# A change to a kernel

A Trainium2 kernel in raw Bass for eight cores. Each change is traced through the code before it is run; then its result is given, and at the end why.

## The inputs

From the reference program:

~~~python
kernel_name = 'mk_recurrent_d1_jaxref_2048_fd1d37'
def setup_inputs(seed: int = 0):
    np.random.seed(seed)
    _w = jnp.asarray
    def _L0_attn_setup():
        import jax, jax.numpy as jnp
        import numpy as np
        N_EMBD = 2048
        N_Q_HEAD = 16
        N_KV_HEADS = 4
        HEAD_SIZE = N_EMBD // N_Q_HEAD
        GROUP = N_Q_HEAD // N_KV_HEADS
        ROPE_BASE = 10000.0
        def apply_rope(x, seq_offset=0):
            B, H, T, D = x.shape
            half = D // 2
            inv_freq = 1.0 / ROPE_BASE ** (jnp.arange(0, half, dtype=jnp.float32) / half)
            pos = jnp.arange(seq_offset, seq_offset + T, dtype=jnp.float32)
            ang = pos[:, None] * inv_freq[None, :]
            cos = jnp.cos(ang)[None, None].astype(x.dtype)
            sin = jnp.sin(ang)[None, None].astype(x.dtype)
            x1, x2 = (x[..., :half], x[..., half:])
            return jnp.concatenate([x1 * cos - x2 * sin, x2 * cos + x1 * sin], axis=-1)
        key = jax.random.key(seed)
        k0, k1, k2, k3, k4 = jax.random.split(key, 5)
        B, T = (4, 2048)
        s = 1.0 / np.sqrt(N_EMBD)
        x = jax.random.normal(k0, (B, T, N_EMBD), dtype=jnp.float32)
        Wq = jax.random.normal(k1, (N_Q_HEAD * HEAD_SIZE, N_EMBD), dtype=jnp.float32) * s
        Wk = jax.random.normal(k2, (N_KV_HEADS * HEAD_SIZE, N_EMBD), dtype=jnp.float32) * s
        Wv = jax.random.normal(k3, (N_KV_HEADS * HEAD_SIZE, N_EMBD), dtype=jnp.float32) * s
        Wp = jax.random.normal(k4, (N_EMBD, N_Q_HEAD * HEAD_SIZE), dtype=jnp.float32) * s
        return {'x': x, 'Wq': Wq, 'Wk': Wk, 'Wv': Wv, 'Wp': Wp}
    _L0_attn_in = _L0_attn_setup()
    def _L0_ffn_setup():
        import jax, jax.numpy as jnp
        import numpy as np
        ZERO_POINT = 128.0
        def _dequant(wq, scale):
            return (wq.astype(jnp.float32) - ZERO_POINT) * scale[:, None]
        key = jax.random.key(seed)
        ks = jax.random.split(key, 7)
        H, I = (2048, 8192)
        B, S = (2, 2048)
        hidden_state = jax.random.normal(ks[0], (B, S, H), dtype=jnp.float32)
        gate_w = jax.random.randint(ks[1], (I, H), 0, 256, dtype=jnp.int32)
        up_w = jax.random.randint(ks[2], (I, H), 0, 256, dtype=jnp.int32)
        down_w = jax.random.randint(ks[3], (H, I), 0, 256, dtype=jnp.int32)
        gate_scale = jax.random.uniform(ks[4], (I,), dtype=jnp.float32) * 0.02
        up_scale = jax.random.uniform(ks[5], (I,), dtype=jnp.float32) * 0.02
        down_scale = jax.random.uniform(ks[6], (H,), dtype=jnp.float32) * 0.02
        return {'hidden_state': hidden_state, 'gate_w': gate_w, 'gate_scale': gate_scale, 'up_w': up_w, 'up_scale': up_scale, 'down_w': down_w, 'down_scale': down_scale}
    _L0_ffn_in = _L0_ffn_setup()
    _d = {
        "L0_attn_x": _L0_attn_in["x"],
        "L0_attn_Wq": _L0_attn_in["Wq"],
        "L0_attn_Wk": _L0_attn_in["Wk"],
        "L0_attn_Wv": _L0_attn_in["Wv"],
        "L0_attn_Wp": _L0_attn_in["Wp"],
        "L0_ffn_gate_w": _L0_ffn_in["gate_w"],
        "L0_ffn_gate_scale": _L0_ffn_in["gate_scale"],
        "L0_ffn_up_w": _L0_ffn_in["up_w"],
        "L0_ffn_up_scale": _L0_ffn_in["up_scale"],
        "L0_ffn_down_w": _L0_ffn_in["down_w"],
        "L0_ffn_down_scale": _L0_ffn_in["down_scale"],
    }
    _x0 = _d["L0_attn_x"]
    _d["L0_attn_x"] = jax.random.normal(jax.random.fold_in(jax.random.key(seed), 1), (8, 2048, 2048), dtype=_x0.dtype)
    del _x0
    return _d
~~~

## The kernel

This version passes the check below. Parts that the changes do not touch are left out, as marked.

~~~python
import numpy as np
from contextlib import ExitStack
import concourse.bass as bass
import concourse.mybir as mybir
from concourse.bass_utils import run_bass_kernel_spmd
from concourse.alu_op_type import AluOpType as OP
F32 = mybir.dt.float32
BF16 = mybir.dt.bfloat16
I32 = mybir.dt.int32
AF = mybir.ActivationFunctionType
AX = mybir.AxisListType.X
T = 2048
CD = 2048
FI = 8192
NT = 16
NCC = 16
NIC = 64
NU = 256
NP = NU // 2
SC = float(1.0 / np.sqrt(128.0))
KB = 1024
SEM_NAMES = (
    ["cst", "msk", "tab", "a_st", "a_mv", "a_sd", "a_rc", "a_mb", "a_xn", "a_tp", "a_ev",
     "kv_mm", "rp", "v_ev", "q_mm", "wv_ld", "prep", "t_sum", "kt_ld", "v_ld",
     "p1", "p2", "p3", "p4", "p5", "p6", "p7", "w_sub", "w_sum",
     "s1", "s5", "r", "q", "c22", "c12", "c21", "ga", "hh",
     "s_mm", "pv_mm", "mx", "nmin", "ex", "lsum", "rcl", "nrm", "y_ev",
     "h_t", "c_mm", "c_ev", "d_mm", "d_sub", "d_sum",
     "d_y1", "d_xa", "d_x1", "d_z1", "d_y2", "d_x2", "d_z2", "d_y3",
     "e_g", "e_sg", "e_o0", "e_o1"]
    + [f"xld{r}" for r in range(4)] + [f"wk_ld{r}" for r in range(4)]
    + [f"cos_ld{r}" for r in range(4)] + [f"q_st{r}" for r in range(4)]
    + [f"k_st{r}" for r in range(4)] + [f"v_st{r}" for r in range(4)]
    + [f"wq_ld{r}" for r in range(2)] + [f"w_ld{r}" for r in range(2)]
    + [f"qp_ld{r}" for r in range(2)] + [f"y_st{r}" for r in range(2)]
    + [f"yc_ld{r}" for r in range(4)]
    + [f"tr{r}" for r in range(4)] + [f"h_st{r}" for r in range(8)]
    + [f"wp_ld{r}" for r in range(8)] + [f"s_st{r}" for r in range(4)]
    + [f"tb_ld{r}" for r in range(11)] + [f"wd_ld{r}" for r in range(3)]
    + [f"xs_ld{r}" for r in range(6)] + [f"o_st{r}" for r in range(4)]
)
def unit(u):
    g, tt, h4 = u // 64, (u % 64) // 4, u % 4
    return g, tt, h4, 128 * (tt + 1)
def chunks(u):
    s = unit(u)[3]
    return [(0, s)] if s <= 1024 else [(0, 1024), (1024, s)]
CH0 = [0]
TWO0 = [0]
for _u in range(NU):
    CH0.append(CH0[-1] + len(chunks(_u)))
    TWO0.append(TWO0[-1] + (len(chunks(_u)) == 2))
NS = 128
F16 = mybir.dt.float16
YORD = [0, 1, 2, 3]
CJOBS = ([(cb, jc) for cb in range(4) for jc in YORD[0:2]]
         + [(cb, jc) for jc in YORD[2:4] for cb in range(4)]
         + [(cb, jc) for cq in range(1, 4) for jc in YORD for cb in range(4 * cq, 4 * cq + 4)])
CBANK = [5, 7, 6, 0, 1, 2, 3, 4]
def y_last(jc):
    return max(p for p in range(NP) if unit(2 * p)[1] // 4 == jc)
def step(n):
    return n // 4, n // 2, n % 2, n % 4 >= 2
def early(n):
    return [] if n in (32, 64, 96) else [2 * n]
def late(n):
    return [2 * n, 2 * n + 1] if n in (32, 64, 96) else [2 * n + 1]
def h_place(i):
    return ((0, 0), (1, 1), (0, 1), (1, 0))[i]
ND = 64
HBLK = {"T2": 0, "B11": 1, "T1": 2, "T3": 3, "B21": 4, "B22": 5, "T4": 6}
HSLOT = {"B11": 0, "B22": 1, "B21": 3, "T1": 0, "T3": 2, "T2": 1, "T4": 3}
NTB = 11
def dstep(d):
    return d // 32, (d // 8) % 4, d % 8
PARTS = {d: [] for d in range(ND + 1)}
for _i, _qs in enumerate([[0], [1, 2], [3], [4, 5], [6], [7], [], [], [8, 9], [10], [11, 12],
                          [13, 14], [15]]):
    PARTS[25 + _i] += [(0, _q) for _q in _qs]
for _i, _qs in enumerate([[0, 1], [2, 3], [4, 5], [6], [7, 8], [9, 10], [11, 12],
                          [13, 14, 15]]):
    PARTS[57 + _i] += [(1, _q) for _q in _qs]
def buf(half, q):
    if half == 0:
        return q % 2, q // 2 + 1
    return q % 6, q // 6 + 1 + (8 if q % 6 < 2 else 0)
def build_program():
    nc = bass.Bass("TRN2", target_bir_lowering=False)
    es = ExitStack()
    S = {n: es.enter_context(nc.semaphore(n)) for n in SEM_NAMES}
    def din(name, shape, dt):
        return nc.dram_tensor(name, shape, dt, kind="ExternalInput").ap()
    x_d = din("x", [T, CD], F32)
    xT_d = din("xT", [CD, T], F32)
    wk_d = din("wk", [4, 128, 2048], F32)
    wv_d = din("wv", [128, 8192], F32)
    wq_d = din("wq", [16, 128, 2048], F32)
    wp_d = din("wp", [16, 128, 2048], F32)
    gw_d = din("gw", [32, 128, 4096], I32)
    uw_d = din("uw", [32, 128, 4096], I32)
    dw_d = din("dw", [32, 128, 4096], I32)
    gs_d = din("gs", [128, 64], F32)
    us_d = din("us", [128, 64], F32)
    ds_d = din("ds", [128, 16], F32)
    cos_d = din("cost", [128, T], F32)
    sin_d = din("sint", [128, T], F32)
    idn_d = din("idn", [128, 128], BF16)
    idh_d = din("idh", [128, 128], F16)
    msk_d = din("msk", [128, 128], BF16)
    out_d = nc.dram_tensor("out", [CD, T], F32, kind="ExternalOutput").ap()
    h_scr = nc.dram_tensor("h_scr", [2, 4, 7, 128, 4096], BF16, kind="Internal").ap()
    s_scr = nc.dram_tensor("s_scr", [CD, T], BF16, kind="Internal").ap()
    k_scr = nc.dram_tensor("k_scr", [4, 128, T], BF16, kind="Internal").ap()
    v_scr = nc.dram_tensor("v_scr", [4, 128, NT, 128], BF16, kind="Internal").ap()
    q_scr = nc.dram_tensor("q_scr", [4, 128, NT, 4, 128], BF16, kind="Internal").ap()
    y_scr = nc.dram_tensor("y_scr", [4, 16, 128, 512], BF16, kind="Internal").ap()
    def small(name, cols, dt=F32):
        return es.enter_context(nc.sbuf_tensor(name, [128, cols], dt))
    idn = small("idn_s", 128, BF16)
    idh = small("idh_s", 128, F16)
    msk = small("msk_s", 128, BF16)
    gs_c = small("gs_c", 64)
    us_c = small("us_c", 64)
    ds_c = small("ds_c", 16)
    eps_c = small("eps_c", 1)
    zp_c = small("zp_c", 1)
    st = [small(f"st{r}", 24) for r in range(2)]
    mv = [small(f"mv{r}", 2) for r in range(4)]
    sd = [small(f"sd{r}", 1) for r in range(4)]
    rc = [small(f"rc{r}", 1) for r in range(4)]
    mb = [small(f"mb{r}", 1) for r in range(4)]
    nm2 = [small(f"nm2_{r}", 2) for r in range(4)]
    nm = [small(f"nm{r}", 1) for r in range(4)]
    ls2 = [small(f"ls2_{r}", 2) for r in range(4)]
    ls = [small(f"ls{r}", 1) for r in range(4)]
    rl = [small(f"rl{r}", 1) for r in range(4)]
    def at(name, kb, cols, dt):
        with ExitStack() as tmp:
            if kb:
                tmp.enter_context(nc.sbuf_tensor(f"pad_{name}", [128, int(kb * KB)],
                                                 mybir.dt.uint8))
            return tmp.enter_context(nc.sbuf_tensor(name, [128, cols], dt))
    def bank(name, b, n, dt=F32):
        with ExitStack() as tmp:
            if b:
                tmp.enter_context(nc.psum_tensor(f"pad_{name}", [128, 512 * b], F32))
            return tmp.enter_context(
                nc.psum_tensor(name, [128, (512 if dt == F32 else 1024) * n], dt))
    XC = [at(f"XC{c}", 16 * c, 8192, F16) for c in range(4)]
    wk = [at(f"wk{r}", 64 + 4 * r, 2048, BF16) for r in range(4)]
    wv = at("wv_t", 80, 8192, BF16)
    vst = [at(f"vst{r}", 96 + r, 512, BF16) for r in range(4)]
    cos_b = at("cos_b", 128, T, F32)
    sin_b = at("sin_b", 136, T, F32)
    t1 = [at(f"t1_{r}", 144 + 2 * r, 512, F32) for r in range(2)]
    t2 = [at(f"t2_{r}", 148 + 2 * r, 512, F32) for r in range(2)]
    wq = [at(f"wq{r}", 152 + 4 * r, 2048, BF16) for r in range(2)]
    xr = [at(f"xr{r}", 160 + 8 * r, CD, F32) for r in range(4)]
    xnb = [at(f"xnb{r}", 192 + 4 * r, CD, F16) for r in range(2)]
    qst = [at(f"qst{r}", 200 + r, 512, BF16) for r in range(4)]
    def halves(c):
        return XC[c][:, 0:4096], XC[c][:, 4096:8192]
    TB = [{f"T{i}": at(f"T{i}_{h}", 64 + 32 * h + 8 * (i - 1), 4096, F16)[:]
           for i in range(1, 5)} for h in range(2)]
    for h in range(2):
        TB[h]["B11"], TB[h]["B21"] = halves(2 * h)
        TB[h]["B12"], TB[h]["B22"] = halves(2 * h + 1)
    raw = [at(f"raw{r}", (160, 16)[r], 4096, F16) for r in range(2)]
    ws = [at(f"ws{r}", (168, 48)[r], 4096, F16) for r in range(2)]
    E = [at(f"E{r}", 128 + 4 * r, T, BF16) for r in range(2)]
    PT = at("PT", 136, 16 * 256, BF16)
    ga = [at(f"ga{r}", 144 + 2 * r, 512, F32) for r in range(8)]
    KT = at("KT", 176, T, BF16)
    V = at("V", 180, NT * 128, BF16)
# ... lines 175 to 184 left out
    YC = [at(f"YC{c}", (64, 80, 32, 96)[YORD.index(c)], 8192, BF16) for c in range(4)]
    TR = [at(f"TR{r}", (0, 8, 16, 24, 48, 56, 112, 120, 196, 32, 40)[r], 4096, BF16)
          for r in range(NTB)]
    wd = [at(f"wd{r}", (128, 176, 160)[r], 4096, F16) for r in range(3)]
    wz = [at(f"wz{r}", (136, 168)[r], 4096, F16) for r in range(2)]
    acc = [at(f"acc{r}", 64 + 4 * r if r < 12 else 144 + 4 * (r - 12), 1024, F32)
           for r in range(16)]
    sv = [at(f"sv{r}", (184, 186, 12, 20, 28, 52)[r], 1024, BF16) for r in range(6)]
    xs = [at(f"xs{r}", (188, 192, 8, 16, 24, 48)[r], 1024, F32) for r in range(6)]
    tp = [bank(f"tp{r}", 2 * r, 2, F16) for r in range(2)]
    jb = [bank(f"jb{r}", 4 + r, 1) for r in range(4)]
    sc = [bank(f"sc{r}", 2 * r, 2) for r in range(2)]
# ... lines 197 to 201 left out
    DY = [bank(f"DY{r}", (5, 0)[r], 1) for r in range(2)]
    DX = [bank(f"DX{r}", (7, 1)[r], 1) for r in range(2)]
    DZ = [bank(f"DZ{r}", (6, 2)[r], 1) for r in range(2)]
    def xcol(cc, t0, n):
        return XC[t0 // 512][:, cc * 512 + t0 % 512:cc * 512 + t0 % 512 + n]
    def y_col(hd, jc):
        return YC[jc][:, hd * 512:hd * 512 + 512]
    def sync_program(e):
        for tt in range(NT):
# ... lines 211 to 230 left out
        for n in range(NS):
            if n % 2 == 0 and n // 2 + 1 < 64:
                load_qp(e, n // 2 + 1)
            if n >= 1:
                if n >= 2 and late(n - 1)[0] != 2 * n - 1:
                    transpose_p(e, 2 * n - 2)
                transpose_p(e, 2 * n - 1)
            if n in (32, 64, 96):
                load_kt(e, n // 32)
            if n >= 2:
                store_y(e, n - 2)
            if n >= 1 and step(n - 1)[3]:
                for blk in ("B11", "B22", "B21"):
                    store_h(e, n - 1, blk)
            if n >= 5 and n % 4 in (1, 2):
                for blk in ("T1", "T3", "T2", "T4"):
                    store_h(e, n - 3, blk)
# ... lines 248 to 265 left out
        for r in range(8):
            e.wait_ge(S[f"h_st{r}"], 16 * (32 if r % 4 == 2 else 64))
        e.wait_ge(S["c_mm"], 16)
        for b in range(9):
# ... lines 270 to 276 left out
    def load_tb(e, b):
        ph = b // 7
        e.dma_start(TR[b % NTB][:], h_scr[ph // 4, ph % 4, b % 7]
                    ).then_inc(S[f"tb_ld{b % NTB}"], 16)
    def load_qp(e, b):
        g, tt = b // 16, b % 16
        if b >= 2:
            e.wait_ge(S["s_mm"], CH0[4 * (b - 1)])
        if b == 0:
            for r in range(4):
                e.wait_ge(S[f"q_st{r}"], 16 * 16)
        e.dma_start(qp[b % 2][:].rearrange("p (h t) -> p h t", h=4), q_scr[g, :, tt, :, :]
                    ).then_inc(S[f"qp_ld{b % 2}"], 16)
    def load_kt(e, g):
        if g:
            e.wait_ge(S["s_mm"], CH0[64 * g])
        e.dma_start(KT[:], k_scr[g]).then_inc(S["kt_ld"], 16)
    def load_v(e, g):
        if g:
            e.wait_ge(S["pv_mm"], 32 * g)
        e.dma_start(V[:], v_scr[g].rearrange("p b d -> p (b d)")).then_inc(S["v_ld"], 16)
    def transpose_p(e, u):
        g, tt, h4, s = unit(u)
        p = u // 2
        e.wait_ge(S["nrm"], u + 1)
        if p >= 1:
            e.wait_ge(S["pv_mm"], p)
        e.dma_start_transpose(
            PT[:].rearrange("p (b c) -> p b c", b=16)[
                :, 0:tt + 1, (u % 2) * 128:(u % 2) * 128 + 128],
            E[u % 2][:, 0:s]).then_inc(S[f"tr{u % 4}"], 16)
    def store_y(e, p):
        g, tt, h4, s = unit(2 * p)
        e.wait_ge(S["y_ev"], p + 1)
        e.dma_start(y_scr[tt // 4, 4 * g + h4:4 * g + h4 + 2, :,
                          (tt % 4) * 128:(tt % 4) * 128 + 128].rearrange("h p t -> p h t"),
                    ys[p % 2][:].rearrange("p (h t) -> p h t", h=2)
                    ).then_inc(S[f"y_st{p % 2}"], 16)
    def load_yc(e, jc):
        e.wait_ge(S["y_st0"], 16 * (y_last(jc) // 2 + 1))
        e.wait_ge(S["y_st1"], 16 * (y_last(jc) // 2 + 1))
        e.dma_start(YC[jc][:].rearrange("p (h t) -> p h t", h=16),
                    y_scr[jc].rearrange("h p t -> p h t")
                    ).then_inc(S[f"yc_ld{jc}"], 16)
    def store_h(e, n, blk):
        k2, mt, half, up = step(n)
        b, i = 2 * k2 + half, HSLOT[blk]
        if blk[0] == "B":
            e.wait_ge(S["hh"], 4 * b + i + 1)
        else:
            e.wait_ge(S["h_t"], 4 * b + ("T1", "T3", "T2", "T4").index(blk) + 1)
        kk = k2 % 8
        e.dma_start(h_scr[half, k2 // 8, HBLK[blk], :, kk * 512:kk * 512 + 512],
                    hs[4 * half + i][:]).then_inc(S[f"h_st{4 * half + i}"], 16)
    def gpsimd_program(e):
# ... lines 332 to 346 left out
        for n in range(NS):
            if n % 2 == 0 and n // 2 + 1 < 64:
                if n == 0:
                    e.wait_ge(S["q_mm"], 64)
                    e.wait_ge(S["t_sum"], 8)
                else:
                    e.wait_ge(S["p4"], n)
                load_w(e, n // 2 + 1)
            if n == 126:
                e.wait_ge(S["p4"], 126)
                load_wp(e, 0)
                load_wp(e, 1)
            e.wait_ge(S["s5"], n + 1)
            e.wait_ge(S["q"], n + 1)
            e.tensor_tensor(qq[:], qq[:], s5[:], OP.add).then_inc(S["c22"], 1)
            if n == 127:
                load_wp(e, 2)
        load_wp(e, 3)
        e.wait_ge(S["hh"], 4 * 64)
        e.wait_ge(S["c_mm"], 8)
        for cb in range(4, 8):
            load_wp(e, cb)
        e.wait_ge(S["pv_mm"], NP)
        load_wd(e, 0)
        e.wait_ge(S["c_mm"], 16)
        for cb in range(8, 12):
            load_wp(e, cb)
        load_wd(e, 1)
        e.wait_ge(S["c_mm"], 32)
        for cb in range(12, 16):
            load_wp(e, cb)
        e.wait_ge(S["c_mm"], 48)
        load_wd(e, 2)
        for d in range(ND):
            if 1 <= d and d + 2 < ND:
                e.wait_ge(S["d_mm"], 7 * d)
                load_wd(e, d + 2)
            if d == 24:
                load_xs(e, 0, 0)
                load_xs(e, 0, 1)
            if d == 56:
                for q in range(6):
                    load_xs(e, 1, q)
            for part in PARTS[d]:
                pool_part(e, *part)
        for part in PARTS[ND]:
            pool_part(e, *part)
        for r in range(4):
            e.wait_ge(S[f"o_st{r}"], 16 * 8)
    def pool_part(e, half, q):
        if on_pool(half, q):
            add_x(e, half, q)
        q += 6 if half else 2
        if q < 16:
            load_xs(e, half, q)
    def load_wd(e, d):
        e.dma_start(wd[d % 3][:], dw_d[d % 32]).then_inc(S[f"wd_ld{d % 3}"], 16)
    def part_done(e, g):
        e.wait_ge(S[f"e_o{g % 2}"], g // 2 + 1)
    def load_xs(e, half, q):
        r = buf(half, q)[0]
        if half == 0 and q >= 2:
            part_done(e, q - 2)
        elif half == 0:
            for i in range(4):
                e.wait_ge(S[f"s_st{i}"], 16 * 16)
        elif q < 6:
            part_done(e, 14)
            part_done(e, 15)
            e.wait_ge(S["d_mm"], 7 * 56)
        else:
            part_done(e, 16 + q - 6)
        e.dma_start(xs[r][:], xT_d[q * 128:(q + 1) * 128, half * 1024:(half + 1) * 1024]
                    ).then_inc(S[f"xs_ld{r}"], 16)
        e.dma_start(sv[r][:], s_scr[q * 128:(q + 1) * 128, half * 1024:(half + 1) * 1024]
                    ).then_inc(S[f"xs_ld{r}"], 16)
    def on_pool(half, q):
        return half == 1 and q % 2 == 1
    def add_x(e, half, q):
        g = 16 * half + q
        e.wait_ge(S["e_sg"], g + 1)
        e.tensor_tensor(acc[q][:], acc[q][:], xs[buf(half, q)[0]][:], OP.add
                        ).then_inc(S[f"e_o{g % 2}"], 1)
    def load_wq(e, h):
        if h >= 2:
            e.wait_ge(S["q_mm"], 4 * (h - 1))
        e.dma_start(wq[h % 2][:], wq_d[h]).then_inc(S[f"wq_ld{h % 2}"], 16)
    def load_wp(e, cb):
        e.dma_start(wp[cb % 8][:], wp_d[cb]).then_inc(S[f"wp_ld{cb % 8}"], 16)
    def load_w(e, mt):
        e.dma_start(raw[mt % 2][:], (uw_d if mt % 2 else gw_d)[mt // 2]
                    ).then_inc(S[f"w_ld{mt % 2}"], 16)
    def t_sum(e, i, dst, x, y):
        if i > 1:
            e.wait_ge(S["t_sum"], i - 1)
        e.tensor_tensor(dst, x, y, OP.subtract).then_inc(S["t_sum"], 1)
    def t_sums(e, i):
        a = TB[i // 5]
        if i % 4 == 1:
            t_sum(e, i, a["T1"], a["B12"], a["B11"])
            t_sum(e, i + 1, a["T2"], a["B22"], a["T1"])
        else:
            t_sum(e, i, a["T3"], a["B22"], a["B12"])
            t_sum(e, i + 1, a["T4"], a["B21"], a["T2"])
    def ln_head(e, tt):
        e.wait_ge(S[f"xld{tt % 4}"], 16 * (tt // 4 + 1))
        if tt >= 2:
            e.wait_ge(S["a_mv"], tt - 1)
        for q in range(4):
            e.bn_stats(st[tt % 2][:, 6 * q:6 * q + 6],
                       xr[tt % 4][:, 512 * q:512 * q + 512]).then_inc(S["a_st"], 1)
        e.wait_ge(S["a_st"], 4 * tt + 4)
        if tt >= 4:
            e.wait_ge(S["a_sd"], tt - 3)
            e.wait_ge(S["a_mb"], tt - 3)
        e.bn_aggr(mv[tt % 4][:], st[tt % 2][:]).then_inc(S["a_mv"], 1)
    def ln_tail(e, tt):
        e.wait_ge(S["a_sd"], tt + 1)
        if tt >= 4:
            e.wait_ge(S["a_xn"], tt - 3)
        e.reciprocal(rc[tt % 4][:], sd[tt % 4][:]).then_inc(S["a_rc"], 1)
        e.wait_ge(S["a_rc"], tt + 1)
        e.scalar_tensor_tensor(mb[tt % 4][:], mv[tt % 4][:, 0:1], -1.0, rc[tt % 4][:],
                               OP.mult, OP.mult).then_inc(S["a_mb"], 1)
# ... lines 471 to 484 left out
    def w_sub(e, mt):
        e.wait_ge(S[f"w_ld{mt % 2}"], 16 * (mt // 2 + 1))
        e.tensor_scalar(raw[mt % 2][:], raw[mt % 2][:], -128.0, None, OP.add
                        ).then_inc(S["w_sub"], 1)
    def w_sums(e, mt, first):
# ... lines 490 to 493 left out
        if first:
# ... lines 495 to 498 left out
            e.tensor_tensor(z2, z1, a11, OP.subtract).then_inc(S["w_sum"], 1)
        else:
            e.tensor_tensor(z3, a11, a21, OP.subtract).then_inc(S["w_sum"], 1)
            e.wait_ge(S["w_sum"], 4 * mt + 2)
            e.tensor_tensor(z4, a12, z2, OP.subtract).then_inc(S["w_sum"], 1)
    def row_max(e, u):
# ... lines 505 to 507 left out
        for i, (a, b) in enumerate(ch):
            e.wait_ge(S["s_mm"], CH0[u] + i + 1)
            dst = nm[u % 4][:] if len(ch) == 1 else nm2[u % 4][:, i:i + 1]
            e.tensor_reduce(dst, sc[(CH0[u] + i) % 2][:, 0:b - a], AX, OP.max,
                            negate=True).then_inc(S["mx"], 1)
# ... lines 513 to 516 left out
    def normalise(e, u):
        ch, s = chunks(u), unit(u)[3]
        e.wait_ge(S["ex"], CH0[u + 1])
        if len(ch) == 2:
# ... lines 521 to 523 left out
            e.reciprocal(rl[u % 4][:], ls[u % 4][:]).then_inc(S["rcl"], 1)
        else:
            e.reciprocal(rl[u % 4][:], ls2[u % 4][:, 0:1]).then_inc(S["rcl"], 1)
        e.wait_ge(S["rcl"], u + 1)
        e.tensor_scalar(E[u % 2][:, 0:s], E[u % 2][:, 0:s], rl[u % 4][:], None,
                        OP.mult).then_inc(S["nrm"], 1)
    def h_part(e, n, i, src):
        k2, mt, half, up = step(n)
        b, k = 2 * k2 + half, 2 * k2 + h_place(i)[0]
        e.wait_ge(S["ga"], 4 * b + i + 1)
        if k2 >= 1:
            e.wait_ge(S[f"h_st{4 * half + i}"], 16 * k2 * (1 if i == 2 else 2))
        e.scalar_tensor_tensor(hs[4 * half + i][:], src[:], us_c[:, k:k + 1], ga[4 * half + i][:],
                               OP.mult, OP.mult).then_inc(S["hh"], 1)
# ... lines 538 to 552 left out
    def piece_read(e, n, i):
        k2, mt, half, up = step(n)
        e.wait_ge(S["hh" if up else "ga"], 4 * (2 * k2 + half) + i + 1)
    def vector_program(e):
        e.memset(zp_c[:], -128.0).then_inc(S["prep"], 1)
# ... lines 558 to 572 left out
        for q in range(64):
            e.wait_ge(S["q_mm"], q + 1)
            if q >= 4:
                e.wait_ge(S[f"q_st{q % 4}"], 16 * (q // 4))
            else:
                e.wait_ge(S[f"k_st{q}"], 64)
            rope(e, 16 + q, jb[q % 4], q % 4, qst[q % 4][:], SC)
# ... lines 580 to 591 left out
        for n in range(NS):
            k2, mt, half, up = step(n)
            more = mt + 1 < 64
            if n >= 4 and n % 4 < 2:
                h_diffs(e, n - 2)
            e.wait_ge(S["p6"], n + 1)
# ... lines 598 to 603 left out
                    normalise(e, u)
            for u in early(n):
                row_max(e, u)
            e.wait_ge(S["p7"], n + 1)
            if n >= 1:
                piece_read(e, n - 1, 1)
            e.tensor_tensor(qq[:], Y_ps[:], s1[n % 2][:], OP.add).then_inc(S["q"], 1)
            if up:
                e.wait_ge(S["p2"], n + 1)
                h_part(e, n, 0, X_ps)
            if half and more:
                w_sums(e, mt + 1, True)
            for u in early(n):
                normalise(e, u)
            e.wait_ge(S["p3"], n + 1)
            e.wait_ge(S["r"], n + 1)
            e.tensor_tensor(rr[:], Z_ps[:], rr[:], OP.add).then_inc(S["c12"], 1)
            if up:
                e.wait_ge(S["c22"], n + 1)
                h_part(e, n, 1, qq)
            e.wait_ge(S["p4"], n + 1)
            e.tensor_tensor(s1[n % 2][:], Y_ps[:], s1[n % 2][:], OP.add
                            ).then_inc(S["c21"], 1)
            if up:
                e.wait_ge(S["c12"], n + 1)
                h_part(e, n, 2, rr)
            if more:
                if half:
                    w_sums(e, mt + 1, False)
                else:
                    w_sub(e, mt + 1)
            if n == NS - 1:
                h_diffs(e, n - 1)
            for u in late(n):
                row_max(e, u)
            if up:
                e.wait_ge(S["c21"], n + 1)
                h_part(e, n, 3, s1[n % 2])
        normalise(e, 2 * NS - 1)
        h_diffs(e, NS - 1)
        for j, (cb, jc) in enumerate(CJOBS):
            e.wait_ge(S["c_mm"], j + 1)
            if j >= 4:
                e.wait_ge(S[f"s_st{j % 4}"], 16 * (j // 4))
            e.tensor_copy(sst[j % 4][:], c_ps[CBANK[j % 8]][:]).then_inc(S["c_ev"], 1)
            if j == 60:
                d_sums(e, 0, True)
                d_sums(e, 0, False)
        for d in range(ND):
            half, ph, rp = dstep(d)
            c1, c2 = acc[2 * rp], acc[2 * rp + 1]
            y, x, z = DY[d % 2], DX[d % 2], DZ[d % 2]
            if ph:
                e.wait_ge(S["d_mm"], 7 * d + 1)
                e.wait_ge(S["d_z2"], d - 7)
                e.tensor_tensor(c1[:, 512:1024], y[:], c1[:, 512:1024], OP.add
                                ).then_inc(S["d_y1"], 1)
            e.wait_ge(S["d_mm"], 7 * d + 2)
            e.wait_ge(S["d_y1"], d + 1)
            if ph == 0:
                e.wait_ge(S["d_x1"], d + 1)
            e.tensor_tensor(c1[:, 512:1024], x[:], c1[:, 512:1024], OP.add
                            ).then_inc(S["d_xa"], 1)
            if ph:
                e.wait_ge(S["d_y2"], d - 7)
                e.wait_ge(S["d_y3"], d - 7)
                e.tensor_tensor(c2[:].rearrange("p (b t) -> p b t", b=2),
                                x[:, None, :].to_broadcast([128, 2, 512]),
                                c2[:].rearrange("p (b t) -> p b t", b=2), OP.add
                                ).then_inc(S["d_x1"], 1)
            e.wait_ge(S["d_mm"], 7 * d + 3)
            e.wait_ge(S["d_x1"], d + 1)
            e.tensor_tensor(c2[:, 512:1024], z[:], c2[:, 512:1024], OP.add
                            ).then_inc(S["d_z1"], 1)
            e.wait_ge(S["d_mm"], 7 * d + 4)
            e.wait_ge(S["d_z1"], d + 1)
            e.tensor_tensor(c2[:, 512:1024], y[:], c2[:, 512:1024], OP.add
                            ).then_inc(S["d_y2"], 1)
            if d + 1 < ND:
                d_sums(e, d + 1, True)
            if ph:
                e.wait_ge(S["d_mm"], 7 * d + 5)
                e.wait_ge(S["d_x2"], d - 7)
                e.tensor_tensor(c1[:, 0:512], x[:], c1[:, 0:512], OP.add
                                ).then_inc(S["d_x2"], 1)
            if d + 1 < ND:
                d_sums(e, d + 1, False)
            e.wait_ge(S["d_mm"], 7 * d + 6)
            e.wait_ge(S["d_xa"], d + 1)
            e.tensor_tensor(c1[:, 512:1024], z[:], c1[:, 512:1024], OP.add
                            ).then_inc(S["d_z2"], 1)
            e.wait_ge(S["d_mm"], 7 * d + 7)
            e.wait_ge(S["d_x1"], d + 1)
            e.tensor_tensor(c2[:, 0:512], y[:], c2[:, 0:512], OP.add
                            ).then_inc(S["d_y3"], 1)
            for part in PARTS[d]:
                combine(e, *part)
        for part in PARTS[ND]:
            combine(e, *part)
    def d_sums(e, d, first):
        w, z = wd[d % 3], wz[d % 2]
        a11, a12, a21, a22 = (w[:, i * 1024:i * 1024 + 1024] for i in range(4))
        z1, z2, z3, z4 = (z[:, i * 1024:i * 1024 + 1024] for i in range(4))
        e.wait_ge(S["d_sub"], d + 1)
        if first:
            if d >= 2:
                e.wait_ge(S["d_mm"], 7 * (d - 2) + 6)
            elif d == 1:
                e.wait_ge(S["c_mm"], 64)
            e.tensor_tensor(z1, a21, a22, OP.add).then_inc(S["d_sum"], 1)
            e.wait_ge(S["d_sum"], 4 * d + 1)
            e.tensor_tensor(z2, z1, a11, OP.subtract).then_inc(S["d_sum"], 1)
        else:
            e.tensor_tensor(z3, a11, a21, OP.subtract).then_inc(S["d_sum"], 1)
            e.wait_ge(S["d_sum"], 4 * d + 2)
            e.tensor_tensor(z4, a12, z2, OP.subtract).then_inc(S["d_sum"], 1)
    def combine(e, half, q):
        g = 16 * half + q
        e.wait_ge(S["e_g"], g + 1)
        r, n = buf(half, q)
        e.wait_ge(S[f"xs_ld{r}"], 32 * n)
        e.tensor_tensor(acc[q][:], acc[q][:], sv[r][:], OP.mult
                        ).then_inc(S["e_sg"], 1)
        if not on_pool(half, q):
            add_x(e, half, q)
    def ln_sqrt(e, tt):
        e.wait_ge(S["a_mv"], tt + 1)
        if tt >= 4:
            e.wait_ge(S["a_rc"], tt - 3)
        e.activation(sd[tt % 4][:], mv[tt % 4][:, 1:2], AF.Sqrt, bias=eps_c[:], scale=1.0
                     ).then_inc(S["a_sd"], 1)
    def ln_apply(e, tt):
        e.wait_ge(S["a_mb"], tt + 1)
        if tt >= 2:
            e.wait_ge(S["a_tp"], tt - 1)
        e.activation(xnb[tt % 2][:], xr[tt % 4][:], AF.Identity, bias=mb[tt % 4][:],
                     scale=rc[tt % 4][:]).then_inc(S["a_xn"], 1)
    def xnT_evict(e, tt):
        e.wait_ge(S["a_tp"], tt + 1)
        e.activation(XC[tt // 4][:].rearrange("p (c t) -> p c t", c=NCC)[
                         :, :, (tt % 4) * 128:(tt % 4 + 1) * 128],
                     tp[tt % 2][:].rearrange("p (c t) -> p c t", c=NCC),
                     AF.Identity).then_inc(S["a_ev"], 1)
    def v_evict(e, tt):
        c, i = tt // 4, tt % 4
        e.wait_ge(S["kv_mm"], 8 * c + 4 + i + 1)
        if c >= 1:
            e.wait_ge(S[f"v_st{i}"], 16 * c)
        e.activation(vst[i][:], jb[i][:], AF.Identity).then_inc(S["v_ev"], 1)
    def kv_store(e, c, i):
        e.wait_ge(S["rp"], 4 * (4 * c + i + 1))
        e.dma_start(k_scr[i, :, c * 512:c * 512 + 512], qst[i][:]
                    ).then_inc(S[f"k_st{i}"], 16)
        e.wait_ge(S["v_ev"], 4 * c + i + 1)
        e.dma_start(v_scr[:, :, 4 * c + i, :].rearrange("g p d -> p g d"),
                    vst[i][:].rearrange("p (g d) -> p g d", g=4)
                    ).then_inc(S[f"v_st{i}"], 16)
    def cos_load(e, c):
        e.dma_start(cos_b[:, c * 512:c * 512 + 512], cos_d[:, c * 512:c * 512 + 512]
                    ).then_inc(S[f"cos_ld{c}"], 16)
        e.dma_start(sin_b[:, c * 512:c * 512 + 512], sin_d[:, c * 512:c * 512 + 512]
                    ).then_inc(S[f"cos_ld{c}"], 16)
    def y_evict(e, p):
        e.wait_ge(S["pv_mm"], p + 1)
        if p >= 2:
            e.wait_ge(S[f"y_st{p % 2}"], 16 * (p // 2))
        e.activation(ys[p % 2][:], o_ps[:, 0:256], AF.Identity).then_inc(S["y_ev"], 1)
    def exps(e, u):
# ... lines 772 to 776 left out
        if len(ch) == 1:
            e.wait_ge(S["mx"], CH0[u + 1])
        else:
            e.wait_ge(S["nmin"], TWO0[u + 1])
        for i, (a, b) in enumerate(ch):
# ... lines 782 to 784 left out
    def gate_part(e, n, i, src):
        k2, mt, half, up = step(n)
        if k2 >= 1:
            e.wait_ge(S["hh"], 4 * (2 * (k2 - 1) + half) + i + 1)
        k = 2 * k2 + h_place(i)[0]
        e.activation(ga[4 * half + i][:], src[:], AF.Silu, scale=gs_c[:, k:k + 1]
                     ).then_inc(S["ga"], 1)
    def scalar_program(e):
# ... lines 793 to 836 left out
        for n in range(NS):
            k2, mt, half, up = step(n)
            e.wait_ge(S["p1"], n + 1)
            if n >= 2:
                piece_read(e, n - 2, 3)
            e.activation(s1[n % 2][:], X_ps[:], AF.Identity).then_inc(S["s1"], 1)
            if n >= 1:
                for u in late(n - 1):
                    exps(e, u)
            e.wait_ge(S["p5"], n + 1)
            if n >= 1:
                e.wait_ge(S["c22"], n)
            e.activation(s5[:], Z_ps[:], AF.Identity).then_inc(S["s5"], 1)
            if n == 126:
                e.wait_ge(S["p6"], 127)
                load_yc(e, YORD[0])
            if n == 127:
                e.wait_ge(S["p4"], 127)
                load_yc(e, YORD[1])
            for u in early(n):
                exps(e, u)
            if not up:
                e.wait_ge(S["p2"], n + 1)
                gate_part(e, n, 0, X_ps)
                e.wait_ge(S["c22"], n + 1)
                gate_part(e, n, 1, qq)
                e.wait_ge(S["c12"], n + 1)
                gate_part(e, n, 2, rr)
            if n >= 1:
                y_evict(e, n - 1)
            if not up:
                e.wait_ge(S["c21"], n + 1)
                gate_part(e, n, 3, s1[n % 2])
        exps(e, 2 * NS - 1)
        y_evict(e, NP - 1)
        for j, (cb, jc) in enumerate(CJOBS):
            e.wait_ge(S["c_ev"], j + 1)
            e.dma_start(s_scr[cb * 128:(cb + 1) * 128, jc * 512:(jc + 1) * 512],
                        sst[j % 4][:]).then_inc(S[f"s_st{j % 4}"], 16)
            if j == 48:
                sub_d(e, 0)
        for d in range(ND):
            half, ph, rp = dstep(d)
            c1, c2 = acc[2 * rp], acc[2 * rp + 1]
            y, x = DY[d % 2], DX[d % 2]
            if ph == 0:
                e.wait_ge(S["d_mm"], 7 * d + 1)
                if half:
                    e.wait_ge(S[f"o_st{2 * rp % 4}"], 16 * (2 * rp // 4 + 1))
                e.activation(c1[:, 512:1024], y[:], AF.Identity).then_inc(S["d_y1"], 1)
                e.wait_ge(S["d_mm"], 7 * d + 2)
                if half:
                    e.wait_ge(S[f"o_st{(2 * rp + 1) % 4}"], 16 * ((2 * rp + 1) // 4 + 1))
                e.activation(c2[:].rearrange("p (b t) -> p b t", b=2),
                             x[:, None, :].to_broadcast([128, 2, 512]), AF.Identity
                             ).then_inc(S["d_x1"], 1)
            if d >= 1 and dstep(d - 1)[1] == 3:
                silus(e, d - 1)
            if d + 1 < ND:
                sub_d(e, d + 1)
            if ph == 0:
                e.wait_ge(S["d_mm"], 7 * d + 5)
                e.activation(c1[:, 0:512], x[:], AF.Identity).then_inc(S["d_x2"], 1)
            if d >= 1:
                for part in PARTS[d - 1]:
                    out_store(e, *part)
        silus(e, ND - 1)
        for part in PARTS[ND - 1] + PARTS[ND]:
            out_store(e, *part)
    def sub_d(e, d):
        e.wait_ge(S[f"wd_ld{d % 3}"], 16 * (d // 3 + 1))
        e.activation(wd[d % 3][:], wd[d % 3][:], AF.Identity, bias=zp_c[:], scale=1.0
                     ).then_inc(S["d_sub"], 1)
    def silus(e, d):
        half, ph, rp = dstep(d)
        for i, done in ((0, ("d_x2", "d_z2")), (1, ("d_y2", "d_y3"))):
            q = 2 * rp + i
            for sem in done:
                e.wait_ge(S[sem], d + 1)
            e.activation(acc[q][:], acc[q][:], AF.Silu, scale=ds_c[:, q:q + 1]
                         ).then_inc(S["e_g"], 1)
    def out_store(e, half, q):
        g = 16 * half + q
        part_done(e, g)
        if g >= 4:
            e.wait_ge(S[f"o_st{g % 4}"], 16 * (g // 4))
        e.dma_start(out_d[q * 128:(q + 1) * 128, half * 1024:(half + 1) * 1024], acc[q][:]
                    ).then_inc(S[f"o_st{g % 4}"], 16)
    def x_transposes(e, tt):
        e.wait_ge(S["a_xn"], tt + 1)
        if tt >= 2:
            e.wait_ge(S["a_ev"], tt - 1)
        for cc in range(NCC):
            i = e.transpose(tp[tt % 2][:, cc * 128:(cc + 1) * 128],
                            xnb[tt % 2][:, cc * 128:(cc + 1) * 128], idh[:])
        i.then_inc(S["a_tp"], 1)
    def rows_job(e, dst, w, jc, done):
        for cc in range(NCC):
            i = e.matmul(dst[:], w[:, cc * 128:(cc + 1) * 128], xcol(cc, jc * 512, 512),
                         start=(cc == 0), stop=(cc == NCC - 1))
        i.then_inc(done, 1)
    def k_job(e, c, hk):
        if hk == 0:
            e.wait_ge(S["a_ev"], 4 * c + 4)
        if c == 0:
            e.wait_ge(S[f"wk_ld{hk}"], 16)
        else:
            e.wait_ge(S["v_ev"], 4 * (c - 1) + hk + 1)
        rows_job(e, jb[hk], wk[hk], c, S["kv_mm"])
    def v_job(e, c, i):
        tt = 4 * c + i
        if tt == 0:
            e.wait_ge(S["wv_ld"], 64)
        e.wait_ge(S["rp"], 4 * tt + 3)
        for cc in range(NCC):
            m = e.matmul(jb[i][:], xcol(cc, tt * 128, 128), wv[:, cc * 512:(cc + 1) * 512],
                         start=(cc == 0), stop=(cc == NCC - 1))
        m.then_inc(S["kv_mm"], 1)
    def product(e, ps, w, blk, x, first, done):
        for cc in range(8):
            i = e.matmul(ps[:], w[:, blk * 1024 + cc * 128:blk * 1024 + cc * 128 + 128],
                         x[:, cc * 512:cc * 512 + 512],
                         start=(first and cc == 0), stop=(cc == 7), skip_group_check=True)
        i.then_inc(done, 1)
    def scores(e, u):
        g, tt, h4, s = unit(u)
        if u % 64 == 0:
            e.wait_ge(S["kt_ld"], 16 * (g + 1))
        if u % 4 == 0:
# ... lines 966 to 993 left out
    def proj_job(e, j):
# ... lines 995 to 1006 left out
        elif j <= 6:
            e.wait_ge(S["ex"], CH0[NU])
        else:
            e.wait_ge(S["y_ev"], NP)
        for hd in range(NCC):
# ... lines 1012 to 1014 left out
    def down_product(e, d, ps, w, blk, h, first):
        tb = 7 * (d // 8) + HBLK[h]
        if d % 8 == 0:
            e.wait_ge(S[f"tb_ld{tb % NTB}"], 16 * (tb // NTB + 1))
        for kk in range(8):
            i = e.matmul(ps[:], w[:, blk * 1024 + kk * 128:blk * 1024 + kk * 128 + 128],
                         TR[tb % NTB][:, kk * 512:kk * 512 + 512],
                         start=(first and kk == 0), stop=(kk == 7), skip_group_check=True)
        i.then_inc(S["d_mm"], 1)
    def bank_free(e, d, sem, b):
        if d >= 2:
            e.wait_ge(S[sem], d - 1)
        else:
            e.wait_ge(S["c_ev"], 57 + 3 * d + b)
    def tensor_program(e):
# ... lines 1030 to 1032 left out
        for c in range(4):
            for hk in range(4):
                k_job(e, c, hk)
                if c < 3 and hk in (0, 2):
                    x_transposes(e, 4 * c + 4 + hk // 2)
            for i in range(4):
                v_job(e, c, i)
                if c < 3 and i in (0, 2):
                    x_transposes(e, 4 * c + 6 + i // 2)
        for q in range(64):
# ... lines 1043 to 1045 left out
            if q < 4:
                e.wait_ge(S["v_ev"], 12 + q + 1)
            else:
                e.wait_ge(S["rp"], 4 * (16 + q - 4) + 3)
            rows_job(e, jb[q % 4], wq[h % 2], jc, S["q_mm"])
# ... lines 1051 to 1082 left out
        for j in range(64):
            if j == 3:
                pv(e, NP - 1)
            proj_job(e, j)
        for d in range(ND):
            w, z = wd[d % 3], wz[d % 2]
            y, x, zp = DY[d % 2], DX[d % 2], DZ[d % 2]
            e.wait_ge(S["d_sum"], 4 * d + 2)
            bank_free(e, d, "d_y3", 0)
            down_product(e, d, y, z, 1, "T2", True)
            bank_free(e, d, "d_x2", 1)
            down_product(e, d, x, w, 0, "B11", True)
            bank_free(e, d, "d_z2", 2)
            down_product(e, d, zp, z, 0, "T1", True)
            e.wait_ge(S["d_sum"], 4 * d + 3)
            e.wait_ge(S["d_y1"], d + 1)
            down_product(e, d, y, z, 2, "T3", False)
            e.wait_ge(S["d_xa"], d + 1)
            e.wait_ge(S["d_x1"], d + 1)
            down_product(e, d, x, w, 1, "B21", False)
            e.wait_ge(S["d_sum"], 4 * d + 4)
# ... lines 1104 to 1109 left out
        def _(e):
            sync_program(e)
        @block.gpsimd
        def _(e):
            gpsimd_program(e)
        @block.vector
        def _(e):
            vector_program(e)
        @block.scalar
        def _(e):
            scalar_program(e)
        @block.tensor
        def _(e):
            tensor_program(e)
    es.close()
    return nc
def _consts():
    import ml_dtypes
# ... lines 1128 to 1134 left out
    msk = np.where(jj > ii, -1e30, 0.0).astype(ml_dtypes.bfloat16)
    return (np.ascontiguousarray(cos.astype(np.float32)),
            np.ascontiguousarray(sin.astype(np.float32)),
            np.ascontiguousarray(idn), np.ascontiguousarray(idh), np.ascontiguousarray(msk))
def _slabs(w, rows, dt):
    w = np.asarray(w, dt)
    o, i = w.shape
    w = w.reshape(o // rows, rows, i // 128, 128).transpose(0, 3, 2, 1)
    return np.ascontiguousarray(w).reshape(o // rows, 128, (i // 128) * rows)
def _pairs(w):
    w = np.asarray(w, np.int32).reshape(32, 2, 128, 2, 8, 128).transpose(0, 5, 1, 3, 4, 2)
    return np.ascontiguousarray(w).reshape(32, 128, 4096)
def _down(w):
    w = np.asarray(w, np.int32).reshape(8, 2, 128, 4, 8, 2, 128)
    return np.ascontiguousarray(w.transpose(3, 0, 6, 1, 5, 4, 2)).reshape(32, 128, 4096)
_NC_CACHE = [None]
def kernel(L0_attn_x, L0_attn_Wq, L0_attn_Wk, L0_attn_Wv, L0_attn_Wp,
# ... lines 1152 to 1176 left out
    res = run_bass_kernel_spmd(nc, in_maps, core_ids=list(range(8)))
    return np.stack([np.ascontiguousarray(np.asarray(res.results[b]["out"]).T)
                     for b in range(8)], axis=0)
if __name__ == "__main__":
# ... lines 1181 to 1183 left out
~~~

## The check

Each version is built for the chip and then run in the instruction-level simulator with its race detector on. The run must end, and the outputs must be finite and agree with the reference within bounds. A version can fail by a data race, a semaphore race, a deadlock, NaN or inf, wrong values, a read of memory that it has not written, or a refusal by the build. The simulator fills memory that was never written with NaN and refuses most reads of bytes that still belong to an earlier tile.

## Change 1, to the kernel above

~~~diff
--- before.py
+++ after.py
@@ -37,6 +37,7 @@
     + [f"tr{r}" for r in range(4)] + [f"h_st{r}" for r in range(8)]
     + [f"wp_ld{r}" for r in range(8)] + [f"s_st{r}" for r in range(4)]
     + [f"tb_ld{r}" for r in range(11)] + [f"wd_ld{r}" for r in range(3)]
+    + [f"wd_st{r}" for r in range(3)]
     + [f"xs_ld{r}" for r in range(6)] + [f"o_st{r}" for r in range(4)]
 )
 def unit(u):
@@ -73,6 +74,8 @@
 NTB = 11
 def dstep(d):
     return d // 32, (d // 8) % 4, d % 8
+def kept(d):
+    return 32 <= d < 56
 PARTS = {d: [] for d in range(ND + 1)}
 for _i, _qs in enumerate([[0], [1, 2], [3], [4, 5], [6], [7], [], [], [8, 9], [10], [11, 12],
                           [13, 14], [15]]):
@@ -108,6 +111,7 @@
     idh_d = din("idh", [128, 128], F16)
     msk_d = din("msk", [128, 128], BF16)
     out_d = nc.dram_tensor("out", [CD, T], F32, kind="ExternalOutput").ap()
+    dw_scr = nc.dram_tensor("dw_scr", [24, 128, 4096], F16, kind="Internal").ap()
     h_scr = nc.dram_tensor("h_scr", [2, 4, 7, 128, 4096], BF16, kind="Internal").ap()
     s_scr = nc.dram_tensor("s_scr", [CD, T], BF16, kind="Internal").ap()
     k_scr = nc.dram_tensor("k_scr", [4, 128, T], BF16, kind="Internal").ap()
@@ -400,7 +404,13 @@
         if q < 16:
             load_xs(e, half, q)
     def load_wd(e, d):
-        e.dma_start(wd[d % 3][:], dw_d[d % 32]).then_inc(S[f"wd_ld{d % 3}"], 16)
+        if 3 <= d < 27:
+            e.wait_ge(S[f"wd_st{d % 3}"], 16 * (d // 3))
+        if kept(d):
+            for r in range(3):
+                e.wait_ge(S[f"wd_st{r}"], 16 * 8)
+        e.dma_start(wd[d % 3][:], dw_scr[d - 32] if kept(d) else dw_d[d % 32]
+                    ).then_inc(S[f"wd_ld{d % 3}"], 16)
     def part_done(e, g):
         e.wait_ge(S[f"e_o{g % 2}"], g // 2 + 1)
     def load_xs(e, half, q):
@@ -704,7 +714,10 @@
         w, z = wd[d % 3], wz[d % 2]
         a11, a12, a21, a22 = (w[:, i * 1024:i * 1024 + 1024] for i in range(4))
         z1, z2, z3, z4 = (z[:, i * 1024:i * 1024 + 1024] for i in range(4))
-        e.wait_ge(S["d_sub"], d + 1)
+        if kept(d):
+            e.wait_ge(S[f"wd_ld{d % 3}"], 16 * (d // 3 + 1))
+        else:
+            e.wait_ge(S["d_sub"], d + 1 if d < 32 else d + 1 - 24)
         if first:
             if d >= 2:
                 e.wait_ge(S["d_mm"], 7 * (d - 2) + 6)
@@ -892,7 +905,7 @@
                              ).then_inc(S["d_x1"], 1)
             if d >= 1 and dstep(d - 1)[1] == 3:
                 silus(e, d - 1)
-            if d + 1 < ND:
+            if d + 1 < ND and not kept(d + 1):
                 sub_d(e, d + 1)
             if ph == 0:
                 e.wait_ge(S["d_mm"], 7 * d + 5)
@@ -907,6 +920,9 @@
         e.wait_ge(S[f"wd_ld{d % 3}"], 16 * (d // 3 + 1))
         e.activation(wd[d % 3][:], wd[d % 3][:], AF.Identity, bias=zp_c[:], scale=1.0
                      ).then_inc(S["d_sub"], 1)
+        if d < 24:
+            e.wait_ge(S["d_sub"], d + 1)
+            e.dma_start(dw_scr[d], wd[d % 3][:]).then_inc(S[f"wd_st{d % 3}"], 16)
     def silus(e, d):
         half, ph, rp = dstep(d)
         for i, done in ((0, ("d_x2", "d_z2")), (1, ("d_y2", "d_y3"))):
~~~

### Trace

1. The diff, hunk by hunk.
 a. `SEM_NAMES` gains `wd_st0..2`.
 b. `kept(d)` is true for d = 32..55.
 c. `dw_scr` is a new DRAM tensor, [24, 128, 4096] F16.
 d. `load_wd` (Pool queue) gains waits on `wd_st`, and for kept d its source becomes `dw_scr[d - 32]`.
 e. `d_sums` (VectorE) waits `wd_ld` for kept d; otherwise it waits `d_sub`, with 24 subtracted from d = 56 on.
 f. `scalar_program` skips `sub_d(d + 1)` when d + 1 is kept.
 g. `sub_d` stores `wd[d % 3]` to `dw_scr[d]` for d < 24, after a wait on its own `d_sub`.

2. Semaphore total. The written-out names are 11 + 9 + 9 + 9 + 9 + 6 + 8 + 4 = 65. The ranged ones are 24 + 8 + 4 + 12 + 12 + 14 + 10 = 84, which gives 149, and 152 with the new three. The Trainium skill gives 256 per core. No SBUF is added.

3. Are the `wd_st` counts right? Load d reuses the slot of d - 3, whose store is number (d - 3)//3 + 1 = d//3 on that semaphore. d = 3 waits 16 on `wd_st0`, which store 0 meets. d = 26 waits 128 on `wd_st2`, and store 23 is the eighth there. d = 27 overwrites step 24, which was not stored. For d = 32 all three are awaited at 128, and 24 stores give 8 per slot. Store d + 3 follows load d + 3, which waited for store d, so two stores never share a semaphore in flight. These counts close.

4. Can the new waits hang? Store 0 is issued in `sub_d(e, 0)` at j == 48 of the scalar's loop, before step 0. Pool first needs it for `load_wd(3)`, at d = 1, after `d_mm` 7. The stores for d = 21, 22, 23 are issued during scalar steps 20..22, and `load_wd(32)` runs at Pool d = 30. The wait on `d_sub` at d + 1 in `sub_d` follows the activation that raises it. No cycle appears.

5. Does the scratch hold the right bytes? `dw_scr[d]` for d = 0..23 receives `wd` after the -128 bias; integers in that range are exact in F16. Step d = 32 reads index 0, which is `dw_d[0]` already shifted, and step 55 reads index 23. `wd` and `dw_scr` are both F16, so the scalar-issued store casts nothing. The activation finishes before the store through `d_sub`, and the load follows the store's full semaphore count.

6. `d_sub` numbering: subs run for d = 0..31 and then 56..63. Sub 56 is number 33, and `d + 1 - 24` gives 33; step 63 gives 40, the total. This agrees.

7. Is kept data visible to TensorE? VectorE waits `wd_ld` at 16 * (d // 3 + 1), then raises `d_sum`, and TensorE waits `d_sum` at 4d + 2 before reading `w`. Load d + 3 needs `d_mm` at 7(d + 1), which follows all the reads. The data path for `wd` holds.

8. Hunks e and f also remove an edge from ScalarE to VectorE: for kept d, VectorE no longer waits on `d_sub`. Question: did any other ordering ride on that edge? The semaphores raised by both engines are `d_y1`, `d_x1` and `d_x2`: by ScalarE in phase 0 and by VectorE in later phases.
 - `d_y1`: VectorE at step 39 waits `d_y1` at 40 before its x add, so the scalar's step 39 increment precedes VectorE's at step 40.
 - `d_x1`: VectorE at step 39 waits `d_x1` at 40 as well. Ordered.
 - `d_x2`: VectorE has no such wait; it is followed in step 9.

9. Phase boundary 39 to 40. ScalarE at d = 39 (ph 0) does `e.activation(c1[:, 0:512], x[:], AF.Identity).then_inc(S["d_x2"], 1)`, reading DX[1], the fortieth increment. VectorE at d = 40 (ph 1) runs `d_sums(e, 41, True)`, then waits `d_mm` at 285 and `d_x2` at 33, then adds DX[0] and raises `d_x2`, meant to be the forty-first.
 Before the change, `d_sums(e, 41, True)` waited `d_sub` at 42. That comes from `sub_d(41)` in scalar iteration 40, behind the iteration 39 `d_x2` in the scalar queue, which is strict FIFO. That wait put the scalar's increment first. Now 41 is kept: VectorE waits `wd_ld2` there, and `sub_d(41)` does not run.

10. Does another line restore the order?
 - `d_x2` at 33 is met by scalar step 32.
 - `d_mm` at 285 needs TensorE step 40's fifth product. TensorE there waited `bank_free(e, 40, "d_x2", 1)`, that is `d_x2` at 39, met by scalar step 38; DX[0] is a different bank from step 39's DX[1]. Its `d_x1` and `d_xa` waits at 41 are met by VectorE at step 40 itself.
 - `wd_ld2` for load 41 needs Pool's `d_mm` at 273, no scalar event.
 - `d_mm` at 7*39 + 6 in `d_sums` comes from TensorE.
 - `d_y1` and `d_x1` of step 39 are raised before the scalar's `d_x2` activation, so seeing them proves nothing about it.
 - Lines 1104 to 1109 of the tensor program are left out; they hold the last products, which by the printed consumers write Z and Y, not X.
 No printed line orders the two increments.

11. Consequence. TensorE at step 41 waits `bank_free(e, 41, "d_x2", 1)`, `d_x2` at 40, meaning that the scalar has drained step 39's DX[1]. VectorE's step 40 increment can be the fortieth instead. TensorE may then start product B11 into DX[1] while ScalarE still reads it. The first fault is a wait that either of two unordered increments can meet; the PSUM conflict follows from it.

12. Other boundaries. From step 7 to 8, neither the call of `sub_d(9)` nor VectorE's wait for it is dropped, since 9 is not kept. From 31 to 32, the scalar runs `silus(e, 31)` first, which waits `d_x2` at 32, before its own step 32 increment; ordered. Only 39 to 40 opens.

13. Weighing. The scratch copy, its counts and its visibility hold. The lost `d_sub` edge at d = 41 leaves `d_x2` raised by ScalarE and VectorE with no order between them, and TensorE's wait at 40 can be met by either. A checker of semaphore order should object regardless of timing, while the bank overlap depends on a slow scalar. The forecast is a semaphore race on `d_x2`.

Verdict before the run: it fails with a semaphore race (chance of passing: 10 in 100).

### Result

The version failed with a semaphore race.

~~~text
SemaphoreRace: PE (I-34283) waits for semaphore $158 d_x2 >= 40, which can be met by Activation (I-16874) (incremented it to 40) and also by DVE (I-12297) (incremented it to 41): on hardware the wait may pass after either.
~~~

## Trying a fix

Steps 9 to 11 found this fault: PE's wait `d_x2` >= 40 is step 41's `bank_free`, Activation's increment to 40 is step 39's, and DVE's to 41 is step 40's. VectorE must wait for the full prior count, `d`, before its own increment.

~~~diff
--- before.py
+++ after.py
@@ -694,5 +694,5 @@
             if ph:
                 e.wait_ge(S["d_mm"], 7 * d + 5)
-                e.wait_ge(S["d_x2"], d - 7)
+                e.wait_ge(S["d_x2"], d)
                 e.tensor_tensor(c1[:, 0:512], x[:], c1[:, 0:512], OP.add
                                 ).then_inc(S["d_x2"], 1)
~~~

At step 40 VectorE now waits for all forty increments, including ScalarE's from step 39, so its own is always the forty-first. ScalarE's increment needs `d_mm` at 278 and nothing from VectorE's step 40, so no cycle forms. In later steps the count is VectorE's own and already on its way. The remaining risk is another ordering that rode on the removed `d_sub` edge; the boundaries of `d_y1` and `d_x1` look closed. Chance of passing: 90 in 100.

The patched version passed the check.

The simulator met no second fault behind the first; the patched version was not run on a chip. The patch cures the fault. It gives up the freedom of VectorE's step 40 add to run before ScalarE's step 39 copy. At steps 9 to 31 and 41 to 63 the wait asks for VectorE's own previous add, a little more than the hand-over needs. The printed code shows no further place to mend.

## Why change 1 failed

Where two engines raise one semaphore by 1 each, a wait for a count shows that the increments it counts are done only if every increment that it does not count is ordered after the wait or after those it counts. Before the change `d_sums(e, 41, True)`, placed ahead of VectorE's step 40 add, gave that order through `d_sub`; the old `d - 7` wait asked at step 40 only for 33, not for step 39's increment to 40.

A chip could be harmed: if VectorE's increment came first, TensorE could write DX[1] while ScalarE still read it, which the Trainium skill's PSUM page gives as a collision with wrong data. It needs ScalarE to lag by about ten products, from `d_mm` 278 to 288, which is more than a step; not run.

The trace in hindsight. The forecast was right, and by the true cause. Steps 8 to 11 decided it. One remark in step 10 is too broad: load 41 does not go without any scalar event, since `load_wd(41)` also waits `wd_st` at 128, for stores that the scalar queue issued by its step 22; these lie before step 39 and order nothing there. Recounted: 65 + 84 = 149 semaphore names, `d_sub` number 33 for step 56, 7 * 40 + 5 = 285, 128 for the last `wd_st` waits.

Step 10 rested partly on the left-out end of the tensor program; the result settles that nothing there orders the pair. Step 8 was right to clear `d_y1` and `d_x1`: VectorE's step 39 waits at 40 order them, and the patched version passed with both left as they were. Its pass supports steps 3 to 7 in the simulator only.

To carry over. When a change removes a wait between two engines, list every semaphore that both engines raise and check, at each hand-over from one to the other, whether that wait was what ordered their increments, directly or through a third engine. Where it was, restore an order, give each engine a semaphore of its own, or show that each later wait counts the increments of both. Check in the same way the reads and writes that the wait ordered.
